# A change to a kernel

A Trainium2 kernel in raw Bass. Each change is traced through the code before it is run; then its result is given, and at the end why.

## The inputs

From the reference program:

~~~python
kernel_name = 'mk_gps_d1_gnn_r16_39c862'
~~~

The reference program's inputs, by name, type and shape:

~~~text
x: float32 [6250, 256]
src: int32 [100000]
dst: int32 [100000]
edge_weight: float32 [100000]
L0_gnn_W1: float32 [256, 512]
L0_gnn_b1: float32 [512]
L0_gnn_W2: float32 [512, 256]
L0_gnn_b2: float32 [256]
L0_mix_kln_weight: float32 [8, 1, 32]
L0_mix_kln_bias: float32 [8, 1, 32]
L0_mix_vln_weight: float32 [8, 1, 32]
L0_mix_vln_bias: float32 [8, 1, 32]
L0_ffn_gate_w: float32 [256, 16]
L0_ffn_gate_b: float32 [16]
L0_ffn_w1: float32 [16, 256, 512]
L0_ffn_b1: float32 [16, 512]
L0_ffn_w2: float32 [16, 512, 256]
L0_ffn_b2: float32 [16, 256]
L0_ffn_gamma: float32 [256]
L0_ffn_beta: float32 [256]
~~~

## The kernel

This version passes the check below. Parts that the changes do not touch are left out, as marked.

~~~python
from contextlib import ExitStack
import concourse.bass as bass
from concourse import mybir
F32 = mybir.dt.float32
I32 = mybir.dt.int32
U32 = mybir.dt.uint32
U16 = mybir.dt.uint16
BF16 = mybir.dt.bfloat16
ALU = mybir.AluOpType
ACT = mybir.ActivationFunctionType
AX = mybir.AxisListType.X
ds = bass.ds
P = 128
LN_EPS = 1e-5
HEADS = 8
class Steps:
    def __init__(self):
        self.n = 0
        self.shift = 0
    def add(self, k=1):
        self.n += k
        return self.shift + self.n
    def back(self, k):
        return self.shift + (self.n - k)
    def enter(self, rounds_done, per_round):
        self.shift = rounds_done * per_round
        self.at, self.per = self.n, per_round
    def leave(self, rounds):
        assert self.n - self.at == self.per, (self.n - self.at, self.per)
        self.n = self.at + rounds * self.per
        self.shift = 0
def gps_layer(nc, x, src, dst, edge_weight, gW1, gb1, gW2, gb2, klw, klb, vlw, vlb,
              gate_w, gate_b, w1, b1, w2, b2, gamma, beta, out):
    N, D = x.shape
    E = src.shape[0]
    H = gW1.shape[1]
    NX, _, F = w1.shape
    HD = D // HEADS
    DC = D // P
    HC = H // P
    FC = F // P
    TOPK = 2
    NT = -(-N // P)
    TAIL = N - (NT - 1) * P
    GT = 7
    NG = NT // GT
    assert NG * GT == NT and NT % 2 == 1
    CH, SC, QB = 7, 112, 7
    NBUF = 4
    EC = CH * SC
    assert P * EC >= E > (P - 1) * EC and SC % (NBUF * QB) == 0
    EFULL = E // EC
    EREST = E - EFULL * EC
    HALF = 8
    ET = -(-((P * EC + NT * (P - 1)) // P) // (2 * HALF)) * 2 * HALF
    EROUNDS = ET // (2 * HALF)
    REC = 4
    BT = -(-ET // P)
    XT = (TOPK * NT * P + NX * (P - 1)) // P
    XT += (XT % 2)
    NJ = TOPK * NT
    NTP = NT * P
    NBLK = 8 * P
    assert XT <= P and NX * NT + P <= NBLK
    rec_dram = nc.dram_tensor("edge_records_sorted", [P, ET * REC], F32).ap()
    xn_dram = nc.dram_tensor("xn_rows", [NT * P, D], F32).ap()
    x2b_dram = nc.dram_tensor("x2_plus_beta", [P, NT * D], F32).ap()
    bucket_dram = nc.dram_tensor("bucket_of_tile", [BT * P], I32).ap()
    ids_dram = nc.dram_tensor("dispatched_ids", [NBLK, P], F32).ap()
    xn2_dram = nc.dram_tensor("xn2_rows", [NTP, D], F32).ap()
    y_dram = nc.dram_tensor("expert_rows", [TOPK * NTP + XT * P, D], F32).ap()
    ctx = ExitStack()
    with ctx:
        def sb(name, shape, dt=F32):
            return ctx.enter_context(nc.sbuf_tensor(name, shape, dt))
        def sem(name):
            return ctx.enter_context(nc.semaphore(name))
        bank = [ctx.enter_context(nc.psum_tensor(f"bank{i}", [P, 512], F32)) for i in range(8)]
# ... lines 79 to 83 left out
        AW = 8 * D + 2 * F + 2 * DC * F + P
        arena = sb("arena", [P, AW])
        def carver(region, size):
            at = [0]
            def carve(words):
                a = at[0]
                at[0] += words
                assert at[0] <= size, (at[0], size)
                return region[:, a:a + words]
            return carve
# ... lines 94 to 118 left out
        gamma_row = carve(D)
        exp_rows = carve(TOPK * GT * D).rearrange("p (k s d) -> p k s d", k=TOPK, d=D)
        mixed = carve(GT * D).rearrange("p (s d) -> p s d", d=D)
        normed = carve(GT * D).rearrange("p (s d) -> p s d", d=D)
# ... lines 123 to 126 left out
        PADB = 2
# ... lines 128 to 132 left out
        bucket_row = carve(BT * P).bitcast(I32)[0:1, :]
        before_b = carve(P // 2).bitcast(BF16)
        ones_pb = carve(P // 2).bitcast(BF16)
        carve = carver(arena, AW)
        nd = carve(GT * D)
# ... lines 138 to 156 left out
        beta_row = carve(D)
        hot = [carve(TOPK * NX).rearrange("p (k e) -> p k e", k=TOPK) for _ in range(2)]
        hot_both = [carve(NX // 2).bitcast(BF16) for _ in range(2)]
        hot_sum = [carve(NX // 2).bitcast(BF16) for _ in range(2)]
        place = carve(NX)
        hot_place = carve(TOPK * NX).rearrange("p (k e) -> p k e", k=TOPK)
        ids_all = carve(NJ)
        carve = carver(arena, AW)
# ... lines 165 to 187 left out
        before = sb("before", [P, P])
# ... lines 189 to 213 left out
        topv = sb("topv", [P, NJ])
        top_f = [sb(f"top_f{i}", [P, TOPK]) for i in range(2)]
        slot2 = [sb(f"slot2_{i}", [P, TOPK]) for i in range(2)]
        slot_idx = [sb(f"slot_idx{i}", [P, TOPK], U32) for i in range(2)]
        slot_id = [sb(f"slot_id{i}", [P, TOPK]) for i in range(2)]
        expert_at = sb("expert_at", [P, NX])
        mix_w = sb("mix_w", [P, NJ])
        tile_expert = sb("tile_expert", [P, 1])
# ... lines 222 to 233 left out
        HA = (GT + 1) // 2
        HALVES = ((0, HA), (HA, GT - HA))
# ... lines 236 to 239 left out
        def row(a):
            return a.rearrange("(o d) -> o d", o=1).partition_broadcast(P).rearrange("p o d -> p (o d)")
        def looped(n):
            return not isinstance(n, int)
        def tile_ends(dve, nb, totals):
            dve.tensor_scalar(tiles_i[:, 0:nb], totals, float(P - 1), None, ALU.add).then_inc(s_dve, 1)
            dve.wait_ge(s_dve, dve_n.add())
            dve.tensor_scalar(tiles_i[:, 0:nb], tiles_i[:, 0:nb], 7, None, ALU.arith_shift_right).then_inc(s_dve, 1)
            dve.wait_ge(s_dve, dve_n.add())
            dve.tensor_copy(tiles_f[:, 0:nb], tiles_i[:, 0:nb]).then_inc(s_dve, 1)
            dve.wait_ge(s_dve, dve_n.add())
            dve.tensor_tensor_scan(ends[:, 0:nb], ones[:, 0:nb], tiles_f[:, 0:nb], 0.0, ALU.mult, ALU.add).then_inc(s_dve, 1)
            dve.wait_ge(s_dve, dve_n.add())
# ... lines 253 to 288 left out
        QCOLS = NBUF * QB
        QROUNDS = EC // QCOLS
        QPERCH = SC // QCOLS
# ... lines 292 to 294 left out
        with nc.Block() as block:
# ... lines 296 to 311 left out
                def flat(a):
                    return a.rearrange("h o d -> (h o d)")
# ... lines 314 to 339 left out
            def _(pool):
                pool.memset(ident[:], 0.0).then_inc(s_poolc, 1)
                pool.memset(before[:], 1.0).then_inc(s_poolc, 1)
                pool.iota(iota_n[:], pattern=[[1, P]], base=0, channel_multiplier=0,
                          allow_small_or_imprecise_dtypes=True).then_inc(s_consts, 1)
                pool.iota(iota_pc[:], pattern=[[P, BT]], base=0, channel_multiplier=1,
                          allow_small_or_imprecise_dtypes=True).then_inc(s_consts, 1)
                pool.iota(lane_i[:], pattern=[[0, 1]], base=0, channel_multiplier=1).then_inc(s_consts, 1)
                pool.wait_ge(s_poolc, 2)
# ... lines 349 to 352 left out
                def stage(r, q):
                    pool.tensor_copy(scat_idx[q], records[:, ds(r * QCOLS + q * QB, QB), 3]).then_inc(s_stage[q], 1)
                    pool.tensor_copy(scat_rec[q], records[:, ds(r * QCOLS + q * QB, QB), :]).then_inc(s_stage[q], 1)
                def send(r, q):
                    pool.wait_ge(s_stage[q], r * 2 + 2)
                    pool.sem_inc(s_apart, 1)
                    for c in range(QB):
                        pool.indirect_dma_start(rec_dram.rearrange("p (t c) -> (p t) c", c=REC),
                                                bass.IndirectOffsetOnAxis(scat_idx[q][:, c:c + 1], 0),
                                                scat_rec[q][:, c, :], None).then_inc(s_scat[q], 16)
                pool.iota(ids_all, pattern=[[P, NT], [NTP, TOPK]], base=0, channel_multiplier=1,
                          allow_small_or_imprecise_dtypes=True).then_inc(s_consts, 1)
                pool.iota(expert_at[:], pattern=[[NTP, NX]], base=0, channel_multiplier=0,
                          allow_small_or_imprecise_dtypes=True).then_inc(s_consts, 1)
                pool.iota(pads, pattern=[[0, PADB], [1, P]], base=TOPK * NTP, channel_multiplier=0,
                          allow_small_or_imprecise_dtypes=True).then_inc(s_consts, 1)
                pool.wait_ge(s_recz, 16)
                pool.wait_ge(s_addr, 1)
# ... lines 371 to 393 left out
            def _(pe):
                pe.wait_ge(s_ones, 1)
                pe.wait_ge(s_consts, 5)
                pe.wait_ge(s_cnt, NT)
                pe.matmul(bank[0][:, 0:NT], ones[:], cnt, start=True, stop=True).then_inc(s_pref, 1)
                pe.matmul(bank[1][:, 0:NT], before[:], cnt, start=True, stop=True).then_inc(s_pref, 1)
                def sums(g):
                    pe.wait_ge(s_nd, g + 1)
                    for k in range(GT):
                        first = not looped(g) and g == 0 and k == 0
                        last = not looped(g) and g == NG - 1 and k == GT - 1
                        for c in range(DC):
                            a = nd[:, k * D + c * P:k * D + (c + 1) * P]
                            pe.matmul(bank[2 + c][:, 0:P], a, a, start=first, stop=last)
                            pe.matmul(bank[4 + c][:, 0:1], a, ones[:, 0:1], start=first, stop=last)
                        mm = pe.matmul(bank[6][:, 0:D], ones[:], nd[:, k * D:(k + 1) * D], start=first, stop=last)
                    mm.then_inc(s_kvmm, 1)
# ... lines 411 to 414 left out
                def turn(t, p):
                    pe.wait_ge(s_xin, t + 1)
                    for c in range(DC):
                        mm = pe.transpose(bank[p][:, c * P:(c + 1) * P], xin[p][:, c * P:(c + 1) * P], ident[:])
                    mm.then_inc(s_xT, 1)
                def attend(t, p):
                    pe.wait_ge(s_xTe, t + 1)
                    for c in range(DC):
                        mm = pe.matmul(bank[2 + p][:, c * P:(c + 1) * P], xT[p][:, c * P:(c + 1) * P], kvm[:, c, :],
                                       start=True, stop=True)
                    mm.then_inc(s_att, 1)
                def step(t, p):
                    turn(t, p)
                    if looped(t) or t >= 1:
                        if looped(t) or t >= 3:
                            pe.wait_ge(s_res, t - 2)
                        attend(t - 1, 1 - p)
# ... lines 432 to 449 left out
                def step(t, p):
                    if looped(t) or t < NT:
                        if looped(t) or t >= 2:
                            act.wait_ge(s_xT, t - 1)
                        act.activation(xin[p], xh[:, ds(t * D, D)], ACT.Copy).then_inc(s_xin, 1)
                    if looped(t) or t >= 1:
                        act.wait_ge(s_xT, t)
                        if looped(t) or t >= 3:
                            act.wait_ge(s_att, t - 2)
                        act.activation(xT[1 - p], bank[1 - p][:, 0:D], ACT.Copy).then_inc(s_xTe, 1)
# ... lines 460 to 467 left out
            def _(dve):
# ... lines 469 to 510 left out
                with dve.Fori(0, CH) as ch:
# ... lines 512 to 539 left out
                    n.leave(CH)
                dve.tensor_tensor(past, iota_pc[:].unsqueeze(2).to_broadcast([P, BT, NT]),
                                  ends[:].unsqueeze(1).to_broadcast([P, BT, NT]), ALU.is_ge).then_inc(s_dve, 1)
                dve.wait_ge(s_dve, n.add())
                dve.tensor_reduce(tile_bucket[:], past, AX, ALU.add).then_inc(s_dve, 1)
                dve.wait_ge(s_dve, n.add())
                dve.tensor_scalar(tile_bucket_i[:], tile_bucket[:], float(NT - 1), None, ALU.min).then_inc(s_bk, 1)
# ... lines 547 to 578 left out
                def heads(g):
                    at = ds(g * (GT * D), GT * D)
                    hv = xh[:, at].rearrange("p (h e) -> p h e", e=HD)
                    ndh = nd.rearrange("p (h e) -> p h e", e=HD)
                    wide = lambda a: a.unsqueeze(2).to_broadcast([P, GT * HEADS, HD])
                    dve.tensor_reduce(hsum, hv, AX, ALU.add).then_inc(s_dve, 1)
                    dve.wait_ge(s_dve, n.add())
                    dve.tensor_scalar(hsum, hsum, 1.0 / HD, None, ALU.mult).then_inc(s_dve, 1)
# ... lines 587 to 590 left out
                    rv = res[:, at].rearrange("p (t d) -> p t d", d=D)
                    dve.tensor_tensor(rv, rv, gb2_row.unsqueeze(1).to_broadcast([P, GT, D]), ALU.add).then_inc(s_dve, 1)
                    dve.wait_ge(s_dve, n.add())
                    dve.wait_ge(s_sq, g + 1)
                    dve.tensor_reduce(hsum, sq.rearrange("p (h e) -> p h e", e=HD), AX, ALU.add).then_inc(s_hss, 1)
                    dve.wait_ge(s_hstd, g + 1)
                    dve.tensor_scalar(hr, hstd, LN_EPS, None, ALU.add).then_inc(s_dve, 1)
# ... lines 598 to 634 left out
                def residual(t, p):
                    dve.wait_ge(s_att, t + 1)
                    at = ds(t * D, D)
                    dve.tensor_tensor(res[:, at], res[:, at], bank[2 + p][:, 0:D], ALU.add).then_inc(s_res, 1)
# ... lines 639 to 650 left out
        ROUND = 2 * HALF
        SUMB = 4
        with nc.Block() as block:
            @block.sync
            def _(sp):
                sp.dma_start(sorted_rec.rearrange("p t c -> p (t c)"), rec_dram).then_inc(s_srec, 16)
                sp.dma_start(bucket_row, bucket_dram.rearrange("(o t) -> o t", o=1)).then_inc(s_bkld, 16)
                sp.dma_start(gW1_sb, gW1.rearrange("(c p) f -> p c f", p=P)).then_inc(s_gw, 16)
                sp.dma_start(gW2_sb, gW2.rearrange("(c p) d -> p c d", p=P)).then_inc(s_gw, 16)
                sp.dma_start(beta_row, row(beta)).then_inc(s_beta, 16)
            @block.scalar
            def _(act):
                def stage(r):
                    for h in range(2):
                        if looped(r):
                            act.wait_ge(s_sum, r * ROUND + (h - 1) * HALF)
                        act.activation(gath_idx[h][:], sorted_rec[:, ds(r * ROUND + h * HALF, HALF), 0],
                                       ACT.Copy).then_inc(s_gst[h], 1)
                act.wait_ge(s_srec, 16)
                stage(0)
                with act.Fori(1, EROUNDS) as r:
                    stage(r)
            @block.gpsimd
            def _(pool):
                with pool.Fori(0, EROUNDS) as r:
                    for h in range(2):
                        pool.wait_ge(s_gst[h], r + 1)
                        pool.sem_inc(s_apart, 1)
                        for c in range(HALF):
                            pool.indirect_dma_start(edge_rows[:, h * HALF + c, :], None, xn_dram,
                                                    bass.IndirectOffsetOnAxis(gath_idx[h][:, c:c + 1], 0)
                                                    ).then_inc(s_gath[h * HALF + c], 16)
            @block.tensor
            def _(pe):
                def sums(r):
                    for c in range(ROUND):
                        pe.wait_ge(s_sel, r * ROUND + c + 1)
                        pe.wait_ge(s_gath[c], r * 16 + 16)
                        if looped(r) or c >= SUMB:
                            pe.wait_ge(s_acc, r * ROUND + c + 1 - SUMB)
                        pe.matmul(bank[c % SUMB][:, 0:D], edge_sel[:, c, :], edge_rows[:, c, :],
                                  start=True, stop=True).then_inc(s_sum, 1)
                sums(0)
                with pe.Fori(1, EROUNDS) as r:
                    sums(r)
            @block.vector
            def _(dve):
                def build(r, h):
                    for c in range(HALF):
                        t = r * ROUND + h * HALF + c
                        dve.tensor_scalar(edge_sel[:, h * HALF + c, :], iota_n[:], sorted_rec[:, ds(t, 1), 1],
                                          sorted_rec[:, ds(t, 1), 2], ALU.is_equal, ALU.mult).then_inc(s_sel, 1)
                def add(r, h):
                    _, buckets = nc.values_load_multi_w_load_instructions(
                        bucket_row[0:1, ds(r * ROUND + h * HALF, HALF)], engines=(nc.vector.engine,),
                        min_val=0, max_val=NT - 1)
                    for c in range(HALF):
                        t = r * ROUND + h * HALF + c
                        dve.wait_ge(s_sum, t + 1)
                        if looped(r) or h or c:
                            dve.wait_ge(s_acc, t)
                        at = ds(buckets[c] * D, D)
                        dve.tensor_tensor(xh[:, at], xh[:, at], bank[(h * HALF + c) % SUMB][:, 0:D],
                                          ALU.add).then_inc(s_acc, 1)
                dve.wait_ge(s_srec, 16)
                build(0, 0)
                build(0, 1)
                dve.wait_ge(s_bkld, 16)
                add(0, 0)
                with dve.Fori(1, EROUNDS) as r:
                    dve.wait_ge(s_acc, r * ROUND - HALF)
                    build(r, 0)
                    add(r - 1, 1)
                    dve.wait_ge(s_acc, r * ROUND)
                    build(r, 1)
                    add(r, 0)
                add(EROUNDS - 1, 1)
        s_w1 = sem("w1_loaded")
        s_hin = sem("h_staged")
        s_hT = sem("h_transposed")
        s_hTe = sem("h_transpose_copied")
        s_g = sem("hidden_sums")
        s_gr = sem("hidden_rows")
        s_o = sem("mlp_rows")
        s_x2 = sem("x2_rows")
        s_x2b = sem("x2_plus_beta_rows")
        s_x2st = [sem(f"x2_stored{i}") for i in range(2)]
        s_var2 = sem("ln2_var")
        s_std2 = sem("ln2_std")
        s_xn2 = sem("xn2_rows")
        s_xn2k = sem("xn2_kept")
        s_x2T = sem("xn2_transposed")
        s_x2Te = sem("xn2_transpose_copied")
        s_l = sem("gate_sums")
        s_lg = sem("logits")
        s_w2 = sem("w2_loaded")
        s_xn2st = sem("xn2_stored")
        s_tri = sem("bf16_constants_made")
        s_hot = sem("choices")
        s_rank = sem("choice_ranks")
        s_place = sem("choice_ranks_read")
        s_slot = sem("choice_slots")
        s_ids = [sem(f"ids_staged{i}") for i in range(2)]
        s_idst = [sem(f"ids_landed{i}") for i in range(2)]
        def tile_at(j, k):
            return j * 2 + k, k % 2, j + k // 2
        def has(t):
            return looped(t) or 0 <= t < NT
        def over(v):
            return looped(v) or v > 0
        def run_steps(eng, step, first, last, j0, j1):
            for k in range(first, 2 * j0):
                step(0, k)
            with eng.Fori(j0, j1) as j:
                step(j, 0)
                step(j, 1)
            for k in range(2 * j1, last + 1):
                step(0, k)
        C_STEPS = (-2, NT + 3, 3, (NT - 3) // 2)
        W2G = 4
        W2_EARLY = (NT - 1) // W2G
        assert W2G * D == FC * D and NT - 1 == W2G * W2_EARLY
        w2_of = lambda e, n: w2[ds(e, n)].rearrange("e (m p) d -> p (e m) d", p=P)
        with nc.Block() as block:
            @block.sync
            def _(sp):
                sp.dma_start(w1_sb, w1.rearrange("e (c p) f -> p e c f", p=P)).then_inc(s_w1, 16)
                def store(t, p):
                    sp.wait_ge(s_x2b, t + 1)
                    sp.dma_start(x2b_dram[:, ds(t * D, D)], x2b[p]).then_inc(s_x2st[p], 16)
                def store_xn2(t):
                    sp.wait_ge(s_xn2k, t + 1)
                    sp.dma_start(xn2_dram[ds(t * P, P), :], xh[:, ds(t * D, D)]).then_inc(s_xn2st, 16)
                def group(g):
                    for k in range(W2G):
                        store(g * W2G + k, k % 2)
                        if looped(g) or g * W2G + k >= 2:
                            store_xn2(g * W2G + k - 2)
                    sp.wait_ge(s_x2, g * W2G + W2G)
                    sp.dma_start(upper[:, ds(g * (FC * D), FC * D)].rearrange("p (m d) -> p m d", d=D),
                                 w2_of(g, 1)).then_inc(s_w2, 16)
                group(0)
                with sp.Fori(1, W2_EARLY) as g:
                    group(g)
                store(NT - 1, (NT - 1) % 2)
                for t in range(NT - 3, NT):
                    store_xn2(t)
                for p in range(2):
                    sp.wait_ge(s_x2st[p], 16 * ((NT + 1 - p) // 2))
                sp.wait_ge(s_xn2st, 16 * NT)
            @block.gpsimd
            def _(pool):
                def step(j, k):
                    t, p, half = tile_at(j, k)
                    pool.wait_ge(s_slot, t + 1)
                    if over(half):
                        pool.wait_ge(s_idst[p], half * (16 * TOPK))
                    pool.sem_inc(s_apart, 1)
                    pool.tensor_copy(slot_idx[p][:], slot2[p][:]).then_inc(s_ids[p], 1)
                    pool.tensor_copy(slot_id[p][:], ids_all[:, ds(t * TOPK, TOPK)]).then_inc(s_ids[p], 1)
                    pool.wait_ge(s_ids[p], half * 2 + 2)
                    pool.sem_inc(s_apart, 1)
                    for c in range(TOPK):
                        pool.indirect_dma_start(ids_dram.rearrange("b (l o) -> (b l) o", o=1),
                                                bass.IndirectOffsetOnAxis(slot_idx[p][:, c:c + 1], 0),
                                                slot_id[p][:, c:c + 1], None).then_inc(s_idst[p], 16)
                run_steps(pool, step, 0, NT - 1, 1, (NT - 1) // 2)
                for p in range(2):
                    pool.wait_ge(s_idst[p], 16 * TOPK * ((NT + 1 - p) // 2))
            @block.tensor
            def _(pe):
                pe.wait_ge(s_gw, 32)
                pe.wait_ge(s_tri, 3)
                ranks = bank[1][:, 0:NX]
                def step(j, k):
                    t, p, _ = tile_at(j, k - 4)
                    if has(t):
                        pe.wait_ge(s_hot, t * 2 + 1)
                        if over(t):
                            pe.wait_ge(s_place, t)
                        pe.matmul(ranks, ones_pb, hot_sum[p], start=True, stop=False)
                        pe.matmul(ranks, before_b, hot_both[p], start=False, stop=True).then_inc(s_rank, 1)
                    t, p, _ = tile_at(j, k)
                    if has(t):
                        pe.wait_ge(s_hTe, t + 1)
                        if over(t - 1):
                            pe.wait_ge(s_gr, (t - 1) * HC)
                        for m in range(HC):
                            for c in range(DC):
                                mm = pe.matmul(bank[2 + p][:, m * P:(m + 1) * P], gW1_sb[:, c, m * P:(m + 1) * P],
                                               hT[p][:, c * P:(c + 1) * P], start=c == 0, stop=c == DC - 1)
                        mm.then_inc(s_g, 1)
                    t, p, _ = tile_at(j, k + 1)
                    if has(t):
                        pe.wait_ge(s_hin, t + 1)
                        if over(t - 1):
                            pe.wait_ge(s_hTe, t - 1)
                        for c in range(DC):
                            mm = pe.transpose(bank[0][:, p * D + c * P:p * D + (c + 1) * P], hin[p][:, c * P:(c + 1) * P], ident[:])
                        mm.then_inc(s_hT, 1)
                    t, p, _ = tile_at(j, k - 1)
                    if has(t):
                        pe.wait_ge(s_gr, t * HC + HC)
                        if over(t - 1):
                            pe.wait_ge(s_x2, t - 1)
                        for m in range(HC):
                            mm = pe.matmul(bank[4 + p][:, 0:D], g1[p][:, m * P:(m + 1) * P], gW2_sb[:, m, :],
                                           start=m == 0, stop=m == HC - 1)
                        mm.then_inc(s_o, 1)
                    t, p, _ = tile_at(j, k - 2)
                    if has(t):
                        pe.wait_ge(s_xn2, t + 1)
                        if over(t):
                            pe.wait_ge(s_x2Te, t)
                        for c in range(DC):
                            mm = pe.transpose(bank[6][:, c * P:(c + 1) * P], xn2[p][:, c * P:(c + 1) * P], ident[:])
                        mm.then_inc(s_x2T, 1)
                    t, p, _ = tile_at(j, k - 3)
                    if has(t):
                        pe.wait_ge(s_x2Te, t + 1)
                        if over(t):
                            pe.wait_ge(s_lg, t)
                        for c in range(DC):
                            mm = pe.matmul(bank[7][:, 0:NX], xn2T[p][:, c * P:(c + 1) * P], gate_sb[:, c, :],
                                           start=c == 0, stop=c == DC - 1)
                        mm.then_inc(s_l, 1)
                run_steps(pe, step, *C_STEPS)
                pe.wait_ge(s_hot, 2 * NT)
                pe.wait_ge(s_place, NT)
                pe.matmul(ranks, ones_pb, hot_sum[NT % 2], start=True, stop=True)
            @block.scalar
            def _(act):
                def step(j, k):
                    t, p, _ = tile_at(j, k)
                    if has(t):
                        act.wait_ge(s_g, t + 1)
                        if over(t - 1):
                            act.wait_ge(s_o, t - 1)
                        for m in range(HC):
                            act.activation(g1[p][:, m * P:(m + 1) * P], bank[2 + p][:, m * P:(m + 1) * P], ACT.Relu,
                                           bias=gb1_col[:, m:m + 1]).then_inc(s_gr, 1)
                    t, p, _ = tile_at(j, k + 1)
                    if has(t):
                        act.wait_ge(s_hT, t + 1)
                        if over(t - 1):
                            act.wait_ge(s_g, t - 1)
                        act.activation(hT[p], bank[0][:, p * D:(p + 1) * D], ACT.Copy).then_inc(s_hTe, 1)
                    t, p, _ = tile_at(j, k + 2)
                    if has(t):
                        if over(t - 1):
                            act.wait_ge(s_hT, t - 1)
                        act.activation(hin[p], xh[:, ds(t * D, D)], ACT.Copy).then_inc(s_hin, 1)
                    t, p, _ = tile_at(j, k - 1)
                    if has(t):
                        act.wait_ge(s_var2, t + 1)
                        act.activation(std2[p][:], mv2[p][:, 1:2], ACT.Sqrt, bias=eps_col[:]).then_inc(s_std2, 1)
                    t, p, _ = tile_at(j, k - 2)
                    if has(t):
                        act.wait_ge(s_x2T, t + 1)
                        if over(t - 1):
                            act.wait_ge(s_l, t - 1)
                        act.activation(xn2T[p], bank[6][:, 0:D], ACT.Copy).then_inc(s_x2Te, 1)
                        act.activation(xh[:, ds(t * D, D)], xn2[p], ACT.Copy).then_inc(s_xn2k, 1)
                run_steps(act, step, *C_STEPS)
            @block.vector
            def _(dve):
                n = dve_n
                dve.tensor_copy(before_b, before[:]).then_inc(s_tri, 1)
                dve.memset(ones_pb, 1.0).then_inc(s_tri, 1)
                dve.memset(hot_sum[0], 0.0).then_inc(s_tri, 1)
                dve.wait_ge(s_tri, 3)
                dve.wait_ge(s_beta, 16)
                def step(j, k):
                    t, p, half = tile_at(j, k - 1)
                    t3, p3, half3 = tile_at(j, k - 3)
                    t4, p4, half4 = tile_at(j, k - 4)
                    if has(t):
                        dve.wait_ge(s_o, t + 1)
                        if over(t - 1):
                            dve.wait_ge(s_xn2k, t - 1)
                        dve.tensor_tensor(x2[p], res[:, ds(t * D, D)], bank[4 + p][:, 0:D], ALU.add).then_inc(s_x2, 1)
                    if has(t3):
                        dve.wait_ge(s_l, t3 + 1)
                        dve.tensor_tensor(logits[:], bank[7][:, 0:NX], gateb_row[:], ALU.add).then_inc(s_lg, 1)
                    if has(t4):
                        dve.wait_ge(s_rank, t4 + 1)
                        dve.tensor_tensor(place, bank[1][:, 0:NX], expert_at[:], ALU.add).then_inc(s_place, 1)
                    if has(t):
                        dve.wait_ge(s_x2, t + 1)
                        dve.bn_stats(st2[:], x2[p]).then_inc(s_dve, 1)
                        stats_at = n.add()
                    if has(t3):
                        dve.wait_ge(s_lg, t3 + 1)
                        dve.sem_inc(s_apart, 1)
                        dve.max(top8[:], logits[:]).then_inc(s_dve, 1)
                        max_at = n.add()
                    if has(t4):
                        dve.wait_ge(s_place, t4 + 1)
                        if over(t4):
                            dve.wait_ge(s_slot, t4)
                        dve.tensor_tensor(hot_place, hot[p4], place.unsqueeze(1).to_broadcast([P, TOPK, NX]),
                                          ALU.mult).then_inc(s_dve, 1)
                        hot_at = n.add()
                    if has(t):
                        dve.wait_ge(s_dve, stats_at)
                        dve.sem_inc(s_apart, 1)
                        dve.bn_aggr(mv2[p][:], st2[:]).then_inc(s_var2, 1)
                    if has(t3):
                        dve.wait_ge(s_dve, max_at)
                        dve.sem_inc(s_apart, 1)
                        dve.max_index(idx8[:], top8[:], logits[:]).then_inc(s_dve, 1)
                        dve.tensor_copy(topv[:, ds(t3 * TOPK, TOPK)], top8[:, 0:TOPK]).then_inc(s_dve, 1)
                        index_at = n.add()
                        n.add()
                    if has(t4):
                        if over(half4):
                            dve.wait_ge(s_ids[p4], half4 * 2)
                        dve.wait_ge(s_dve, hot_at)
                        dve.tensor_reduce(slot2[p4][:], hot_place, AX, ALU.add).then_inc(s_slot, 1)
                    if has(t3):
                        dve.wait_ge(s_dve, index_at)
                        dve.tensor_copy(top_f[p3][:], idx8[:, 0:TOPK]).then_inc(s_dve, 1)
                        top_at = n.add()
                    if has(t):
                        if over(half):
                            dve.wait_ge(s_x2st[p], half * 16)
                        dve.tensor_tensor(x2b[p], x2[p], beta_row, ALU.add).then_inc(s_x2b, 1)
                    if has(t3):
                        dve.wait_ge(s_dve, top_at)
                        dve.tensor_tensor(hot[p3], top_f[p3][:].unsqueeze(2).to_broadcast([P, TOPK, NX]),
                                          iota_n[:, 0:NX].unsqueeze(1).to_broadcast([P, TOPK, NX]),
                                          ALU.is_equal).then_inc(s_dve, 1)
                        hot3_at = n.add()
                    if has(t):
                        dve.wait_ge(s_std2, t + 1)
                        dve.reciprocal(rstd2[:], std2[p][:]).then_inc(s_dve, 1)
                        rstd_at = n.add()
                    if has(t3):
                        dve.wait_ge(s_dve, hot3_at)
                        dve.tensor_tensor(hot_both[p3], hot[p3][:, 0, :], hot[p3][:, 1, :], ALU.add).then_inc(s_hot, 1)
                        hot_both_at = t3 * 2 + 1
                    if has(t):
                        dve.wait_ge(s_dve, rstd_at)
                        dve.tensor_scalar(xn2[p], x2[p], mv2[p][:, 0:1], rstd2[:], ALU.subtract, ALU.mult).then_inc(s_xn2, 1)
                        dve.wait_ge(s_xn2, t + 1)
                    if has(t3):
                        dve.wait_ge(s_hot, hot_both_at)
                        dve.tensor_tensor(hot_sum[1 - p3], hot_sum[p3], hot_both[p3], ALU.add).then_inc(s_hot, 1)
                first, last, j0, j1 = C_STEPS
                for k in range(first, 2 * j0):
                    step(0, k)
                with dve.Fori(j0, j1) as j:
                    n.enter(j - j0, 2 * 8)
                    step(j, 0)
                    step(j, 1)
                    n.leave(j1 - j0)
                for k in range(2 * j1, last + 1):
                    step(0, k)
        s_gap = sem("gate_gaps")
        s_gape = sem("gate_exps")
        s_block = sem("id_blocks")
        s_idt = sem("tile_ids_loaded")
        s_wide = sem("tile_experts")
        s_row = sem("tile_expert_rows")
        s_pick = sem("bias_picks")
        s_b1 = sem("first_biases")
        s_turn = sem("tile_ids_transposed")
        s_tiles = sem("tile_tables")
        W2_LATE = NX - W2_EARLY
        with nc.Block() as block:
            @block.sync
            def _(sp):
                sp.dma_start(upper[:, W2_EARLY * (FC * D):NX * (FC * D)].rearrange("p (m d) -> p m d", d=D),
                             w2_of(W2_EARLY, W2_LATE)).then_inc(s_w2, 16)
            @block.gpsimd
            def _(pool):
                pool.wait_ge(s_block, 1)
                pool.indirect_dma_start(ids_tile[0:XT, :], None, ids_dram,
                                        bass.IndirectOffsetOnAxis(block_i[0:XT, :], 0)).then_inc(s_idt, 16)
            @block.tensor
            def _(pe):
                pe.wait_ge(s_wide, 1)
                pe.matmul(bank[0][0:96, 0:P], expert_wide, ident[:], start=True, stop=True).then_inc(s_row, 1)
                pe.wait_ge(s_pick, 2)
                for m in range(FC):
                    mm = pe.matmul(bank[2][:, m * XT:(m + 1) * XT], bias_split[:, m * P:(m + 1) * P], pick_all[:, 0:XT],
                                   start=True, stop=True)
                mm.then_inc(s_b1, 1)
                pe.wait_ge(s_idt, 16)
                pe.transpose(bank[3][:, 0:XT], ids_tile[0:XT, :], ident[0:XT, 0:XT]).then_inc(s_turn, 1)
            @block.scalar
            def _(act):
                act.wait_ge(s_gap, 1)
                act.activation(gap_e, gap, ACT.Exp).then_inc(s_gape, 1)
            @block.vector
            def _(dve):
                n = dve_n
                tv = topv[:].rearrange("p (t k) -> p t k", k=TOPK)
                mw = mix_w[:].rearrange("p (t k) -> p t k", k=TOPK)
                tile_ends(dve, NX, bank[1][:, 0:NX])
                dve.tensor_tensor(past_x, iota_pc[:, 0:1].to_broadcast([P, NX - 1]), ends[:, 0:NX - 1],
                                  ALU.is_ge).then_inc(s_dve, 1)
                dve.wait_ge(s_dve, n.add())
                dve.tensor_reduce(tile_expert[:], past_x, AX, ALU.add).then_inc(s_dve, 1)
                dve.tensor_tensor(past_tiles, past_x, tiles_f[:, 0:NX - 1], ALU.mult).then_inc(s_dve, 1)
                dve.wait_ge(s_dve, n.add(2))
                dve.tensor_copy(expert_wide, tile_expert[:].to_broadcast([P, 96])).then_inc(s_wide, 1)
                dve.tensor_reduce(first_tile, past_tiles, AX, ALU.add).then_inc(s_dve, 1)
                dve.tensor_scalar(block_f, tile_expert[:], float(NT), iota_pc[:, 0:1], ALU.mult, ALU.add).then_inc(s_dve, 1)
                dve.wait_ge(s_dve, n.add(2))
                dve.tensor_tensor(block_f, block_f, first_tile, ALU.subtract).then_inc(s_dve, 1)
                dve.wait_ge(s_dve, n.add())
                dve.tensor_copy(block_i, block_f).then_inc(s_block, 1)
                dve.wait_ge(s_row, 1)
                dve.tensor_copy(expert_row[:], bank[0][0:1, 0:P]).then_inc(s_pick, 1)
                dve.tensor_scalar(pick_all[:], bank[0][0:96, 0:P], lane32[:], None, ALU.is_equal).then_inc(s_pick, 1)
                dve.tensor_tensor(gap, tv[:, :, 1], tv[:, :, 0], ALU.subtract).then_inc(s_gap, 1)
# ... lines 1068 to 1078 left out
                dve.tensor_scalar(second, ids, float(NTP), -float(NTP), ALU.is_ge, ALU.mult).then_inc(s_dve, 1)
                dve.tensor_scalar(pad, ids, float(TOPK * NTP), None, ALU.is_ge).then_inc(s_dve, 1)
                dve.wait_ge(s_dve, n.add(5))
                dve.tensor_tensor(node1, ids, second, ALU.add).then_inc(s_dve, 1)
# ... lines 1083 to 1100 left out
        E_STEPS = (-2, XT, 2, (XT - 2) // 2)
        AHEAD = 4
        G_STEPS = (-AHEAD, XT, 2, (XT - AHEAD) // 2)
        def is_tile(t):
            return looped(t) or 0 <= t < XT
        with nc.Block() as block:
            @block.gpsimd
            def _(pool):
                def step(j, k):
                    t, p, half = tile_at(j, k - 1)
                    if is_tile(t):
                        if over(half):
                            pool.wait_ge(s_yst[p], half * 16)
                        pool.sem_inc(s_apart, 1)
                        pool.tensor_copy(dest_idx[p][:], dest_all[:, ds(t, 1)]).then_inc(s_ydi[p], 1)
                    t, p, half = tile_at(j, k + AHEAD)
                    if is_tile(t):
                        if over(half):
                            pool.wait_ge(s_tok[p], half * 16)
                        pool.sem_inc(s_apart, 1)
                        pool.tensor_copy(tok_idx[p][:], node_all[:, ds(t, 1)]).then_inc(s_tki[p], 1)
                    t, p, half = tile_at(j, k - 1)
                    if is_tile(t):
                        pool.wait_ge(s_ydi[p], half + 1)
                        pool.wait_ge(s_yr, t + 1)
                        pool.sem_inc(s_apart, 1)
                        pool.indirect_dma_start(y_dram, bass.IndirectOffsetOnAxis(dest_idx[p][:], 0),
                                                yrow[p], None).then_inc(s_yst[p], 16)
                    t, p, half = tile_at(j, k + AHEAD)
                    if is_tile(t):
                        pool.wait_ge(s_tki[p], half + 1)
                        if over(t - 1):
                            pool.wait_ge(s_tT, t - 1)
                        pool.sem_inc(s_apart, 1)
                        pool.indirect_dma_start(tok[p], None, xn2_dram,
                                                bass.IndirectOffsetOnAxis(tok_idx[p][:], 0)).then_inc(s_tok[p], 16)
# ... lines 1137 to 1140 left out
            def _(pe):
                pe.wait_ge(s_w2, 16 * (W2_EARLY + 1))
                pe.wait_ge(s_pick, 2)
                def step(j, k):
                    t, p, _ = tile_at(j, k)
                    if is_tile(t):
                        pe.wait_ge(s_tTe, t + 1)
                        pe.wait_ge(s_w1t, t + 1)
                        if over(t - 1):
                            pe.wait_ge(s_hr, (t - 1) * FC)
                        for m in range(FC):
                            for c in range(DC):
                                mm = pe.matmul(bank[2 + p][:, m * P:(m + 1) * P],
                                               w1_tile[p][:, c * F + m * P:c * F + (m + 1) * P],
                                               tokT[p][:, c * P:(c + 1) * P], start=c == 0, stop=c == DC - 1)
                        mm.then_inc(s_h, 1)
                    t, p, half = tile_at(j, k + 2)
                    if is_tile(t):
                        pe.wait_ge(s_tok[p], half * 16 + 16)
                        if over(t - 1):
                            pe.wait_ge(s_tTe, t - 1)
                        for c in range(DC):
                            mm = pe.transpose(bank[p][:, c * P:(c + 1) * P], tok[p][:, c * P:(c + 1) * P], ident[:])
                        mm.then_inc(s_tT, 1)
                    t, p, _ = tile_at(j, k - 1)
                    if is_tile(t):
                        e = pe.value_load(expert_row[0:1, ds(t, 1)], min_val=0, max_val=NX - 1)
                        pe.wait_ge(s_pk, t + 1)
                        if over(t - 1):
                            pe.wait_ge(s_yr, t - 1)
                        pe.matmul(bank[6 + p][:, 0:D], pick[p], bias_split[:, F:F + D], start=True, stop=False)
                        pe.wait_ge(s_hr, t * FC + FC)
                        for m in range(FC):
                            mm = pe.matmul(bank[6 + p][:, 0:D], hidT[p][:, m * P:(m + 1) * P],
                                           upper[:, ds(e * (FC * D) + m * D, D)], start=False, stop=m == FC - 1)
                        mm.then_inc(s_y, 1)
                run_steps(pe, step, *E_STEPS)
            @block.scalar
            def _(act):
                act.wait_ge(s_w1, 16)
                act.wait_ge(s_pick, 2)
                def step(j, k):
                    t, p, _ = tile_at(j, k + 1)
                    if is_tile(t):
                        e = act.value_load(expert_row[0:1, ds(t, 1)], min_val=0, max_val=NX - 1)
                        if over(t - 1):
                            act.wait_ge(s_h, t - 1)
                        act.activation(w1_tile[p], lower[:, ds(e * (DC * F), DC * F)], ACT.Copy).then_inc(s_w1t, 1)
                    t, p, _ = tile_at(j, k + 2)
                    if is_tile(t):
                        act.wait_ge(s_tT, t + 1)
                        if over(t - 1):
                            act.wait_ge(s_h, t - 1)
                        act.activation(tokT[p], bank[p][:, 0:D], ACT.Copy).then_inc(s_tTe, 1)
                run_steps(act, step, *E_STEPS)
            @block.vector
            def _(dve):
                def step(j, k):
                    t, p, _ = tile_at(j, k)
                    if is_tile(t):
                        dve.wait_ge(s_h, t + 1)
                        if over(t - 1):
                            dve.wait_ge(s_y, t - 1)
                        for m in range(FC):
                            dve.tensor_scalar(hidT[p][:, m * P:(m + 1) * P], bank[2 + p][:, m * P:(m + 1) * P],
                                              b1_tile[:, ds(t + m * XT, 1)], 0.0, ALU.add, ALU.max).then_inc(s_hr, 1)
                        dve.tensor_scalar(pick[p], ones_b[:], pick_all[:, ds(t, 1)], None, ALU.mult).then_inc(s_pk, 1)
                    t, p, half = tile_at(j, k - 1)
                    if is_tile(t):
                        dve.wait_ge(s_y, t + 1)
                        if over(half):
                            dve.wait_ge(s_yst[p], half * 16)
                        dve.tensor_copy(yrow[p], bank[6 + p][:, 0:D]).then_inc(s_yr, 1)
# ... lines 1214 to 1224 left out
        with nc.Block() as block:
            @block.scalar
            def _(act):
                def rounds(r):
                    for h, (k0, m) in enumerate(HALVES):
                        act.wait_ge(s_fvar[h], r * m + m)
                        act.activation(std[:, k0:k0 + m], mv[:, k0:k0 + m, 1], ACT.Sqrt, bias=eps_col[:]).then_inc(s_fstd[h], 1)
                with act.Fori(0, NG) as r:
                    rounds(r)
            @block.sync
            def _(sp):
                def load(r, h):
                    k0, m = HALVES[h]
                    if looped(r) or r >= 1:
                        sp.wait_ge(s_fmix[h], r * m)
                    for k in range(TOPK):
                        sp.dma_start(exp_rows[:, k, k0:k0 + m, :],
                                     y_dram[ds(r * (GT * P) + (k * NTP + k0 * P), m * P), :]
                                     .rearrange("(t p) d -> p t d", p=P)).then_inc(s_frow[h], 16)
                    if looped(r) or r >= 1:
                        sp.wait_ge(s_fout[h], r)
                    sp.dma_start(x2b_in[:, k0:k0 + m, :].rearrange("p s d -> p (s d)"),
                                 x2b_dram[:, ds(r * (GT * D) + k0 * D, m * D)]).then_inc(s_fx2[h], 16)
                def store(r, h):
                    k0, m = HALVES[h]
                    sp.wait_ge(s_fout[h], r + 1)
                    whole = m if looped(r) or r * GT + k0 + m < NT else m - 1
                    sp.dma_start(out[ds(r * (GT * P) + k0 * P, whole * P), :].rearrange("(t p) d -> p t d", p=P),
                                 out_rows[:, k0:k0 + whole, :]).then_inc(s_fost[h], 16)
                    if whole < m:
                        sp.dma_start(out[(NT - 1) * P:N, :], out_rows[0:TAIL, k0 + whole, :]).then_inc(s_fost[h], 16)
# ... lines 1256 to 1267 left out
            def _(dve):
                n = dve_n
                def half(r, h):
                    k0, m = HALVES[h]
                    dve.wait_ge(s_frow[h], r * (16 * TOPK) + 16 * TOPK)
                    for k in range(m):
                        dve.scalar_tensor_tensor(mixed[:, k0 + k, :], exp_rows[:, 0, k0 + k, :],
                                                 mix_w[:, ds(r * (GT * TOPK) + (k0 + k) * TOPK, 1)],
                                                 xh[:, ds(r * (GT * D) + (k0 + k) * D, D)], ALU.mult, ALU.add).then_inc(s_dve, 1)
                    n.add(m)
                    for k in range(m):
                        dve.wait_ge(s_dve, n.back(m - 1 - k))
                        dve.scalar_tensor_tensor(mixed[:, k0 + k, :], exp_rows[:, 1, k0 + k, :],
                                                 mix_w[:, ds(r * (GT * TOPK) + (k0 + k) * TOPK + 1, 1)],
                                                 mixed[:, k0 + k, :], ALU.mult, ALU.add).then_inc(s_fmix[h], 1)
                    for k in range(m):
# ... lines 1284 to 1290 left out
                def finish(r, h):
# ... lines 1292 to 1299 left out
                    nv, ov = normed[:, k0:k0 + m, :], out_rows[:, k0:k0 + m, :]
                    dve.tensor_tensor(nv, nv, gamma_row.unsqueeze(1).to_broadcast([P, m, D]), ALU.mult).then_inc(s_dve, 1)
                    dve.wait_ge(s_dve, n.add())
                    dve.wait_ge(s_fx2[h], r * 16 + 16)
# ... lines 1304 to 1307 left out
                def rounds(r):
                    half(r, 0)
                    half(r, 1)
                    finish(r, 0)
                    finish(r, 1)
# ... lines 1313 to 1320 left out
_INS = ["x", "src", "dst", "edge_weight", "L0_gnn_W1", "L0_gnn_b1", "L0_gnn_W2", "L0_gnn_b2",
# ... lines 1322 to 1324 left out
def kernel(**inputs):
# ... lines 1326 to 1328 left out
    from concourse.bass_utils import run_bass_kernel_spmd as _run
    nc = _bacc.Bacc("TRN2", target_bir_lowering=False, num_devices=1)
    arrays, args = {}, []
    for name in _INS:
        a = _np.ascontiguousarray(inputs[name])
        arrays[f"in_{name}"] = a
        args.append(nc.dram_tensor(f"in_{name}", a.shape, _mybir.dt.from_np(a.dtype), kind="ExternalInput").ap())
    out = nc.dram_tensor("out_rows_dram", inputs["x"].shape, _mybir.dt.float32, kind="ExternalOutput").ap()
# ... lines 1337 to 1340 left out
~~~

## The check

Each version is built for the chip and then run in the instruction-level simulator with its race detector on. The run must end, and the outputs must be finite and agree with the reference within bounds. A version can fail by a data race, a semaphore race, a deadlock, NaN or inf, wrong values, a read of memory that it has not written, or a refusal by the build. The simulator fills memory that was never written with NaN and refuses most reads of bytes that still belong to an earlier tile.

## Change 1, to the kernel above

~~~diff
--- before.py
+++ after.py
@@ -766,7 +766,7 @@
                 step(j, 1)
             for k in range(2 * j1, last + 1):
                 step(0, k)
-        C_STEPS = (-2, NT + 3, 3, (NT - 3) // 2)
+        C_STEPS = (-2, NT + 4, 4, (NT - 3) // 2)
         W2G = 4
         W2_EARLY = (NT - 1) // W2G
         assert W2G * D == FC * D and NT - 1 == W2G * W2_EARLY
@@ -823,13 +823,6 @@
                 pe.wait_ge(s_tri, 3)
                 ranks = bank[1][:, 0:NX]
                 def step(j, k):
-                    t, p, _ = tile_at(j, k - 4)
-                    if has(t):
-                        pe.wait_ge(s_hot, t * 2 + 1)
-                        if over(t):
-                            pe.wait_ge(s_place, t)
-                        pe.matmul(ranks, ones_pb, hot_sum[p], start=True, stop=False)
-                        pe.matmul(ranks, before_b, hot_both[p], start=False, stop=True).then_inc(s_rank, 1)
                     t, p, _ = tile_at(j, k)
                     if has(t):
                         pe.wait_ge(s_hTe, t + 1)
@@ -865,6 +858,13 @@
                         for c in range(DC):
                             mm = pe.transpose(bank[6][:, c * P:(c + 1) * P], xn2[p][:, c * P:(c + 1) * P], ident[:])
                         mm.then_inc(s_x2T, 1)
+                    t, p, _ = tile_at(j, k - 4)
+                    if has(t):
+                        pe.wait_ge(s_hot, t * 2 + 1)
+                        if over(t):
+                            pe.wait_ge(s_place, t)
+                        pe.matmul(ranks, ones_pb, hot_sum[p], start=True, stop=False)
+                        pe.matmul(ranks, before_b, hot_both[p], start=False, stop=True).then_inc(s_rank, 1)
                     t, p, _ = tile_at(j, k - 3)
                     if has(t):
                         pe.wait_ge(s_x2Te, t + 1)
@@ -923,7 +923,10 @@
                 def step(j, k):
                     t, p, half = tile_at(j, k - 1)
                     t3, p3, half3 = tile_at(j, k - 3)
-                    t4, p4, half4 = tile_at(j, k - 4)
+                    t5, p5, half5 = tile_at(j, k - 5)
+                    if has(t5):
+                        dve.wait_ge(s_rank, t5 + 1)
+                        dve.tensor_tensor(place, bank[1][:, 0:NX], expert_at[:], ALU.add).then_inc(s_place, 1)
                     if has(t):
                         dve.wait_ge(s_o, t + 1)
                         if over(t - 1):
@@ -932,9 +935,6 @@
                     if has(t3):
                         dve.wait_ge(s_l, t3 + 1)
                         dve.tensor_tensor(logits[:], bank[7][:, 0:NX], gateb_row[:], ALU.add).then_inc(s_lg, 1)
-                    if has(t4):
-                        dve.wait_ge(s_rank, t4 + 1)
-                        dve.tensor_tensor(place, bank[1][:, 0:NX], expert_at[:], ALU.add).then_inc(s_place, 1)
                     if has(t):
                         dve.wait_ge(s_x2, t + 1)
                         dve.bn_stats(st2[:], x2[p]).then_inc(s_dve, 1)
@@ -944,11 +944,11 @@
                         dve.sem_inc(s_apart, 1)
                         dve.max(top8[:], logits[:]).then_inc(s_dve, 1)
                         max_at = n.add()
-                    if has(t4):
-                        dve.wait_ge(s_place, t4 + 1)
-                        if over(t4):
-                            dve.wait_ge(s_slot, t4)
-                        dve.tensor_tensor(hot_place, hot[p4], place.unsqueeze(1).to_broadcast([P, TOPK, NX]),
+                    if has(t5):
+                        dve.wait_ge(s_place, t5 + 1)
+                        if over(t5):
+                            dve.wait_ge(s_slot, t5)
+                        dve.tensor_tensor(hot_place, hot[p5], place.unsqueeze(1).to_broadcast([P, TOPK, NX]),
                                           ALU.mult).then_inc(s_dve, 1)
                         hot_at = n.add()
                     if has(t):
@@ -962,11 +962,11 @@
                         dve.tensor_copy(topv[:, ds(t3 * TOPK, TOPK)], top8[:, 0:TOPK]).then_inc(s_dve, 1)
                         index_at = n.add()
                         n.add()
-                    if has(t4):
-                        if over(half4):
-                            dve.wait_ge(s_ids[p4], half4 * 2)
+                    if has(t5):
+                        if over(half5):
+                            dve.wait_ge(s_ids[p5], half5 * 2)
                         dve.wait_ge(s_dve, hot_at)
-                        dve.tensor_reduce(slot2[p4][:], hot_place, AX, ALU.add).then_inc(s_slot, 1)
+                        dve.tensor_reduce(slot2[p5][:], hot_place, AX, ALU.add).then_inc(s_slot, 1)
                     if has(t3):
                         dve.wait_ge(s_dve, index_at)
                         dve.tensor_copy(top_f[p3][:], idx8[:, 0:TOPK]).then_inc(s_dve, 1)
@@ -995,6 +995,8 @@
                         dve.wait_ge(s_xn2, t + 1)
                     if has(t3):
                         dve.wait_ge(s_hot, hot_both_at)
+                        if over(t3):
+                            dve.wait_ge(s_rank, t3)
                         dve.tensor_tensor(hot_sum[1 - p3], hot_sum[p3], hot_both[p3], ALU.add).then_inc(s_hot, 1)
                 first, last, j0, j1 = C_STEPS
                 for k in range(first, 2 * j0):
~~~

### Trace

1. The hunks in order.
 - `C_STEPS`: last step NT+3 becomes NT+4, first loop index 3 becomes 4. Used by PE, Scalar and Vector.
 - PE, first hunk: the rank block for tile k-4 leaves the top of `step` (bank 1, `hot_sum`, `hot_both`, `s_hot`, `s_place`, `s_rank`).
 - PE, second hunk: the same block returns between the `xn2` transpose of k-2 and the gate matmul of k-3.
 - Vector, first hunk: t4 becomes t5 = k-5, and the `place` add moves to the head of the step.
 - Vector, second hunk: the old `place` add goes.
 - Vector, third and fourth hunks: `hot_place` and `slot2` now use t5, p5, half5.
 - Vector, last hunk: a new `wait_ge(s_rank, t3)` stands before `hot_sum[1 - p3]` is written.

2. Step ranges. NT is odd, a multiple of 7, and NT-1 is a multiple of 4, so NT is 21, 49 or 77. With NT=21, `j1` is 9. Unrolled steps run -2..7, the loop covers j=4..8 (steps 8..17), then 18..25. At j=4, k=0: t5=3, parity (-5)%2=1, half5=4+(-3)=1, consistent with tile 3. The largest loop index is step 17 with k+2, tile 19 < 21. At step 25, t5=20=NT-1, so the last tile gets its slot. PE and Scalar at step 25 find no tile in range. No tile is lost or doubled.

3. Count of `s_dve`. A full step adds `bn_stats`, `max`, `hot_place`, `max_index`, `topv` copy, `top_f`, `hot`, `reciprocal`: 8. `n.enter(j - j0, 2 * 8)` still matches, and j0 comes from `C_STEPS`, so the shift is 0 at j=4. The `n.add()` order equals the issue order. `hot_at` is set and used under the same `has(t5)`. The assertion in `leave` holds.

4. Does the place/rank ring deadlock? PE step k rank(k-4) needs `s_hot` ≥ 2(k-4)+1, made in Vector step k-1, and `s_place` ≥ k-4, meaning place(k-5), which is first in Vector step k. That add waits `s_rank` ≥ k-4, rank(k-5) of PE step k-1. The new wait at the end of Vector step k is `s_rank` ≥ k-3, rank(k-4) of PE step k, which depends only on the head of Vector step k. At k=4: rank(0) needs `s_hot` ≥ 1 (Vector step 3) and no place; the end of Vector step 4 has t3=1 and waits `s_rank` ≥ 1. At k=5: place(0) waits `s_rank` ≥ 1, then rank(1) waits `s_place` ≥ 1, then the wait for 2 is met. No cycle inside this ring.

5. Could the later position of rank stall the gate matmul that Vector awaits? Vector step k waits `s_l` for k-3 after place(k-5). The gate follows rank(k-4), which needs only that place and the previous Vector step. The `xn2` transpose of k-2 before it needs `s_xn2` ≥ k-1, from Vector step k-1, and `s_x2Te` from Scalar step k-1. Scalar step k-1 needs `s_var2` from Vector step k-1. Scalar step k waits on the variance of k-1, issued after logits in Vector step k, while PE step k needs nothing later than Scalar step k-1: `s_hTe` ≥ k+1, `s_hin` ≥ k+2, `s_gr` ≥ k*HC. All arrows point backwards; no hang.

6. `hot`: t5 and t3 now share parity. Does the write of tile k-3 destroy tile k-5 before it is read? In step k `hot_place` reads `hot[p5]`; then `dve.wait_ge(s_dve, hot_at)` stands before the slot reduction, and only afterwards is `hot[p3]` written. At step 5: tile 0 is read from `hot[0]`, that read is awaited, then tile 2 is written. Step 4 wrote `hot[1]` only. The write follows a completed read.

7. `hot_both[p3]` for tile k-3 replaces tile k-5. PE read it in rank(k-5), and the head wait `s_rank` ≥ t5+1 = k-4 covers that. Vector read it for `hot_sum` of k-5; the wait for `s_hot` ≥ 2(k-4)+1 in step k-1 lies above that increment, 2(k-5)+2. At steps 3 and 4, where t5 is absent, the two buffers get their first writes. Covered.

8. `hot_sum[1 - p3]` at step k overwrites the sum that rank(k-4) reads. The old middle wait on rank(k-4) is gone. The replacement is `dve.wait_ge(s_rank, t3)`, with t3=k-3, so ranks 0..k-4 are complete. At step 3 t3=0 and `hot_sum[1]` has no reader yet. At step 4 `hot_sum[0]` is replaced after rank(0). With NT=21, at the last, step 23, t3=20 waits 20, rank(19), which reads `hot_sum[1]`, the target. `s_rank` is attached to the second matmul, and the Trainium skill's TensorE page has matmuls completing in program order, so the first, which reads `hot_sum`, is finished too. RAW holds: `s_hot` ≥ 2t+1 includes the sum of tile t-1, count 2t.

9. Bank 1. rank(t) waits `s_place` ≥ t, so Vector's read of tile t-1 is over; Vector reads after `s_rank` ≥ t+1. The PSUM page requires bank-and-quadrant separation between engines, and this alternation gives it. The pair start=True/start=False is contiguous on PE and touches no other group's bank; gate uses bank 7, the `xn2` transpose bank 6.

10. `place`, `hot_place`, `slot2`. `place` is rewritten at the head of step k; its reader `hot_place` of k-6 was awaited by `hot_at` in step k-1. `hot_place` waits `s_slot` ≥ t5. `slot2[p5]` waits `s_ids[p5]` ≥ 2*half5: for tile 2 that is 2, both Pool copies of tile 0. Pool still waits `s_slot` ≥ t+1 and never gets ahead. Each of these semaphores has one incrementing engine.

11. Orders the old earlier `s_rank` wait might have carried: `xn2[p]` for k-1 replaces k-3, read by PE and Scalar. `s_xn2k` ≥ k-2 covers the Scalar read, and Scalar had waited on `s_x2T` ≥ k-2, so PE's read too. `mv2`/`std2` are covered by `s_std2`. Bank 0 is covered by `s_hTe` ≥ k+1 before the transpose of k+1.

12. The end. PE waits `s_hot` ≥ 2*NT and `s_place` ≥ NT, the latter from Vector step NT+4 after rank(NT-1) of PE step NT+3. `hot_sum[NT % 2]` = `hot_sum[1]`, the target of tile NT-1 (parity 0). Operands and shapes are those of before; no buffer grows.

13. Weighing. No fault was met. The riskiest new access is the overwrite of `hot_sum[1 - p3]` while PE may still read it, closed by `dve.wait_ge(s_rank, t3)`; next is the `hot` buffer reused at a distance of two tiles, closed by the `hot_at` wait. The forecast is a pass.

Verdict before the run: it passes the check (chance of passing: 95 in 100).

### Result

The version passed the check.

## Why change 1 passed

A near version deadlocked:

~~~text
DeadlockException: Deadlock detected!
simulate(): machine quiescent with 13 timeline(s) still parked — deadlock:
  Core 0: DVE waits for PE, PE waits for DVE.
  The program has branches, so an instruction said to be still to come may never run.
  Core 0: DVE is stuck at I-3955 (TensorTensor, kernel.py:934): gate_sums (Sem185) is 2 and must be >= 3. PE I-3288 (Matmult, kernel.py:874) would add 1, but comes 4 instructions after I-3283, where PE is stuck; 10 more instructions would add to it.
[cut]
~~~

From that version to this one:

~~~diff
--- before.py
+++ after.py
@@ -925,4 +925,7 @@
                     t3, p3, half3 = tile_at(j, k - 3)
                     t5, p5, half5 = tile_at(j, k - 5)
+                    if has(t5):
+                        dve.wait_ge(s_rank, t5 + 1)
+                        dve.tensor_tensor(place, bank[1][:, 0:NX], expert_at[:], ALU.add).then_inc(s_place, 1)
                     if has(t):
                         dve.wait_ge(s_o, t + 1)
@@ -933,7 +936,4 @@
                         dve.wait_ge(s_l, t3 + 1)
                         dve.tensor_tensor(logits[:], bank[7][:, 0:NX], gateb_row[:], ALU.add).then_inc(s_lg, 1)
-                    if has(t5):
-                        dve.wait_ge(s_rank, t5 + 1)
-                        dve.tensor_tensor(place, bank[1][:, 0:NX], expert_at[:], ALU.add).then_inc(s_place, 1)
                     if has(t):
                         dve.wait_ge(s_x2, t + 1)
~~~

The code decides this case. PE runs in program order and `rank(k-4)` precedes the gate matmul of tile k-3, as it did before the change; new is that `place` of tile k-5 is made one Vector step later. That rank waits `pe.wait_ge(s_place, t)`, so for k-4 ≥ 1 it needs `place` of tile k-5, which Vector makes in the same step k. Vector's logits add needs that gate through `dve.wait_ge(s_l, t3 + 1)`. The `place` add must therefore come before the logits wait. The passing version puts it at the head of the step, where it waits only on `rank(k-5)`, issued in PE step k-1.

The near version had it after the logits add. In step 5, t3=2, so Vector waits `s_l` ≥ 3 with value 2, exactly the message's `gate_sums (Sem185) is 2 and must be >= 3`. The gate matmul I-3288 lies behind PE's stuck I-3283. That instruction is likely the wait of `rank(1)` for `s_place` ≥ 1, since the message does not name its semaphore. `place(0)` stood behind Vector's blocked logits add, which closes the cycle.

The `hot_sum` overwrite is held separately by `dve.wait_ge(s_rank, t3)`; no run shown tests its absence.

On a chip. No chip run of this version is shown, and a pass in the simulator leaves that open.

The trace in hindsight. The forecast was right. Steps 4 and 5 decided it: `place` is "first in Vector step k", and the gate "follows rank(k-4), which needs only that place and the previous Vector step". That is the arrow the near version reverses.

Step 2 is false in "NT is 21, 49 or 77": `assert XT <= P` excludes 77, since XT is at least 2*77 = 154 > 128, and x has 6250 rows, so NT is 49.

Step 11 is false in "`mv2`/`std2` are covered by `s_std2`" for `std2`: Scalar's overwrite for tile k-1 is held by `s_var2` ≥ k, incremented after Vector awaited the reciprocal of k-3.

Neither changes the outcome. The pass agrees with steps 6 to 10 on the ring buffers.

To carry over. When the producer of a semaphore is delayed into the pipeline step whose block waits on it, check that it is issued before its own engine's wait for work that the other engine runs behind that block. Run the first step where both tiles exist.
